# A change to a kernel

A Trainium2 kernel in raw Bass. Each change is traced through the code before it is run; then its result is given, and at the end why.

## The inputs

From the reference program:

~~~python
kernel_name = 'mk_decoder_preln_d4_seqx_r8_9e159d'
~~~

The reference program's inputs, by name, type and shape:

~~~text
x: float32 [8, 256, 128]
ctx_1024: float32 [8, 64, 128]
mask_1xSxS2_if1: int32 [1, 256, 64]
L0_attn_Wq: float32 [128, 128]
L0_attn_Wk: float32 [128, 128]
L0_attn_Wv: float32 [128, 128]
L0_attn_Wo: float32 [128, 128]
L0_attn_norm_w: float32 [16]
L0_xattn_Wq: float32 [128, 128]
L0_xattn_bq: float32 [128]
L0_xattn_Wk: float32 [128, 128]
L0_xattn_bk: float32 [128]
L0_xattn_Wv: float32 [128, 128]
L0_xattn_bv: float32 [128]
L0_xattn_Wo: float32 [128, 128]
L0_xattn_bo: float32 [128]
L0_ffn_weight: float32 [128, 128]
L0_ffn_bias: float32 [128]
L1_attn_W_kv: float32 [128, 32]
L1_attn_g_kv: float32 [32]
L1_attn_W_kdec: float32 [32, 128]
L1_attn_W_vdec: float32 [32, 128]
L1_attn_W_q: float32 [128, 64]
L1_attn_W_qdec: float32 [64, 128]
L1_attn_W_krope: float32 [128, 512]
L1_attn_W_qrope: float32 [64, 512]
L1_attn_W_o: float32 [128, 128]
L1_ffn_centroids: float32 [16, 128]
L1_ffn_expert_biases: float32 [16]
L1_ffn_Wr: float32 [16, 128, 128]
L1_ffn_br: float32 [16, 128]
L1_ffn_Ws: float32 [2, 128, 128]
L1_ffn_bs: float32 [2, 128]
L2_attn_q_proj_weight: float32 [128, 128]
L2_attn_k_proj_weight: float32 [128, 128]
L2_attn_v_proj_weight: float32 [128, 128]
L2_attn_o_proj_weight: float32 [128, 128]
L2_xattn_Wq: float32 [128, 128]
L2_xattn_bq: float32 [128]
L2_xattn_Wk: float32 [128, 128]
L2_xattn_bk: float32 [128]
L2_xattn_Wv: float32 [128, 128]
L2_xattn_bv: float32 [128]
L2_xattn_Wo: float32 [128, 128]
L2_xattn_bo: float32 [128]
L2_ffn_router_w: float32 [64, 128]
L2_ffn_e_bias: float32 [64]
L2_ffn_gate_w: float32 [64, 128, 64]
L2_ffn_up_w: float32 [64, 128, 64]
L2_ffn_down_w: float32 [64, 64, 128]
L2_ffn_sh_gate_w: float32 [128, 256]
L2_ffn_sh_up_w: float32 [128, 256]
L2_ffn_sh_down_w: float32 [256, 128]
L3_attn_wq: float32 [128, 128]
L3_attn_wk: float32 [128, 128]
L3_attn_wv: float32 [128, 128]
L3_attn_wo: float32 [128, 128]
L3_attn_norm1_w: float32 [128]
L3_attn_norm2_w: float32 [128]
L3_attn_w1: float32 [512, 128]
L3_attn_w2: float32 [128, 512]
L3_attn_w3: float32 [512, 128]
L3_xattn_Wq: float32 [128, 128]
L3_xattn_bq: float32 [128]
L3_xattn_Aq: float32 [16, 128]
L3_xattn_Bq: float32 [128, 16]
L3_xattn_Wf: float32 [256, 128]
L3_xattn_bf: float32 [256]
L3_xattn_Af: float32 [16, 128]
L3_xattn_Bf: float32 [256, 16]
L3_xattn_Wp: float32 [128, 128]
L3_xattn_bp: float32 [128]
L3_xattn_Ap: float32 [16, 128]
L3_xattn_Bp: float32 [128, 16]
L3_ffn_Wr: float32 [8, 128]
L3_ffn_W1: float32 [8, 512, 128]
L3_ffn_b1: float32 [8, 512]
L3_ffn_W2: float32 [8, 128, 512]
L3_ffn_b2: float32 [8, 128]
~~~

## The kernel

This version passes the check below. Parts that the changes do not touch are left out, as marked.

~~~python
from contextlib import ExitStack, contextmanager
import numpy as np
import concourse.bass as bass
from concourse import mybir
F32 = mybir.dt.float32
F32R = mybir.dt.float32r
BF16 = mybir.dt.bfloat16
I32 = mybir.dt.int32
ALU = mybir.AluOpType
ACT = mybir.ActivationFunctionType
X = mybir.AxisListType.X
ds = bass.ds
P = 128
B = 8
S = 256
T = S // P
TILES = B * T
C = 64
NEG = -1.0e30
LN_EPS = 1e-5
class Steps:
    def __init__(self, eng, sem, turn, per_turn):
        self.eng, self.sem, self.turn, self.per_turn, self.n = eng, sem, turn, per_turn, 0
# ... lines 24 to 26 left out
    def settle(self):
        self.eng.wait_ge(self.sem, self.turn * self.per_turn + self.n)
# ... lines 29 to 34 left out
        def sem(what):
            sems.append(own.enter_context(nc.semaphore(f"{name}_{what}")))
            return sems[-1]
# ... lines 38 to 45 left out
def inverse_root(own, v, y, a):
    dve = own.eng
# ... lines 48 to 59 left out
def norm_scales(dve, net, sem):
    own = Steps(dve, sem, 0, NORM_STEPS)
    st = net.stats
    half, d = net.norm_a[:], net.norm_b[:]
    own.done(dve.tensor_tensor(half, st[:, :, 1], st[:, :, 4], ALU.add))
# ... lines 65 to 67 left out
    own.done(dve.tensor_scalar(net.mean[:], half, 0.5, None, ALU.mult))
# ... lines 69 to 81 left out
def residual(own, net, b, y, tiles=T):
    dve = own.eng
    rows = net.x[:, ds(b * tiles, tiles), :]
    own.done(dve.tensor_tensor(rows, rows, y, ALU.add))
# ... lines 86 to 89 left out
def linear_attention(nc, net):
    H, D, G = 8, 16, 2
    J = H // G
# ... lines 93 to 95 left out
    with layer(nc, "l0a") as (sem, sb):
# ... lines 97 to 99 left out
        kT = sb("kT", [P, G, S])
        qT = sb("qT", [P, G, J, S])
        v1 = sb("v1", [P, T, H, 32])
# ... lines 103 to 110 left out
        cleared = sem("cleared")
# ... lines 112 to 127 left out
        with nc.Block() as block:
            @block.gpsimd
            def _(pool):
                pool.memset(qT[:], 0.0).then_inc(cleared, 1)
                pool.memset(v1[:], 0.0).then_inc(cleared, 1)
                pool.wait_ge(cleared, 2)
                pool.memset(v1[:, :, :, D:D + 1], 1.0).then_inc(cleared, 1)
            @block.tensor
            def _(pe):
                pe.wait_ge(net.loaded["L0_attn"], 16)
                pe.wait_ge(net.loaded["consts"], 16)
                with pe.Fori(0, B) as b:
# ... lines 140 to 153 left out
                    for i, (k, q) in enumerate(((0, 0), (1, 1), (0, 1))):
                        for g in range(G):
                            last = pe.matmul(ps[:, s_bank[i] + g, :], kT[:, g, k * P:(k + 1) * P],
                                             qT[:, g, :, q * P:(q + 1) * P], start=True, stop=True)
# ... lines 158 to 160 left out
                    for g in range(G):
                        for k in range(T):
                            for j in range(J):
# ... lines 164 to 168 left out
                                last = pe.matmul(out, v1[:, k, hd, :], rhs, start=(k == 0), stop=(k == T - 1))
# ... lines 170 to 185 left out
            def _(act):
                act.wait_ge(cleared, 3)
                with act.Fori(0, B) as b:
                    act.wait_ge(hT_psum, b + 1)
                    act.copy(hT[:], hT_ps).then_inc(hT_ready, 1)
                    act.wait_ge(qkv_psum, b + 1)
                    for j in range(J):
                        rows = slice(32 * j, 32 * j + 32)
                        act.copy(qT[rows, :, j, :], q_ps[rows, :].rearrange("p (g s) -> p g s", g=G)).then_inc(q_ready, 1)
                    act.wait_ge(s_psum, 3 * b + 3)
                    act.copy(sT[:, :, P:S], bank_pair(s_bank[2])).then_inc(s_full, 1)
                    act.wait_ge(o_psum, b + 1)
                    act.copy(oT[:], o_ps).then_inc(oT_ready, 1)
# ... lines 199 to 201 left out
                    act.copy(onT[:], onT_ps).then_inc(onT_ready, 1)
            @block.vector
            def _(dve):
# ... lines 205 to 207 left out
                dve.wait_ge(cleared, 3)
                norm_scales(dve, net, norm_step)
                dve.wait_ge(norm_step, NORM_STEPS)
                with dve.Fori(0, B) as b:
# ... lines 212 to 214 left out
                    dve.tensor_copy(kT[:].rearrange("p g s -> p (g s)"), k_ps).then_inc(kv_ready, 1)
                    dve.tensor_copy(v1[:, :, :, 0:D], v_ps.rearrange("p (t h d) -> p t h d", t=T, h=H)).then_inc(kv_ready, 1)
                    for i, at in enumerate((0, S)):
                        dve.wait_ge(s_psum, 3 * b + i + 1)
                        dve.tensor_tensor(sT[:, :, at:at + P], bank_pair(s_bank[i]),
                                          tril_kq.unsqueeze(1).to_broadcast([P, H, P]), ALU.mult).then_inc(s_diag, 1)
# ... lines 221 to 228 left out
                    own.done(dve.tensor_tensor(o[:], ov[:, :, 0:D], rden[:].unsqueeze(2).to_broadcast([P, T * H, D]), ALU.mult))
# ... lines 230 to 236 left out
                    own.done(dve.tensor_tensor(sq[:], o[:], var[:].unsqueeze(2).to_broadcast([P, T * H, D]), ALU.mult))
                    own.settle()
                    dve.tensor_tensor(o[:], sq[:], w["norm_w"].unsqueeze(1).to_broadcast([P, T * H, D]), ALU.mult).then_inc(on_ready, 1)
# ... lines 240 to 242 left out
H16, D8 = 16, 8
PAIRS = H16 // 2
SLOT = P // 2
def in_turn(eng, steps):
    def turn(b, behind=True, ahead=True):
        for lead, step in steps:
            if (lead < 0 and not behind) or (lead > 0 and not ahead):
                continue
            step(b + lead)
    for lead, step in steps:
        if lead > 0:
            step(0)
    turn(0, behind=False)
    with eng.Fori(1, B - 1) as b:
        turn(b)
    turn(B - 1, ahead=False)
    for lead, step in steps:
        if lead < 0:
            step(B - 1)
def is_first(b):
    return isinstance(b, int) and b == 0
def split_maxima(dve, b, nmax, nrest, mparts, m_step, m_ready):
    dve.tensor_copy(mparts[:, :, 0:H16], nmax[:]).then_inc(m_ready, 1)
    dve.wait_ge(m_ready, 3 * b + 1)
    dve.tensor_tensor(nrest[:], nmax[:], mparts[:, :, 0:H16], ALU.subtract).then_inc(m_step, 1)
    dve.wait_ge(m_step, b + 1)
    dve.tensor_copy(mparts[:, :, H16:2 * H16], nrest[:]).then_inc(m_ready, 1)
    dve.wait_ge(m_ready, 3 * b + 2)
    dve.tensor_tensor(mparts[:, :, 2 * H16:3 * H16], nrest[:], mparts[:, :, H16:2 * H16], ALU.subtract).then_inc(m_ready, 1)
class SplitProjections:
    dtype = BF16
    expands = 0
    scale = D8 ** -0.5
    K_PARTS, Q_PARTS = ((0, 0, 3), (1, 3, 6), (2, 6, 8)), ((0, 0, 8), (1, 1, 8), (2, 2, 6))
    def __init__(self, net, name, sem, sb, ps):
# ... lines 278 to 289 left out
        self.tok = sb("tok", [P, 2, T * H16, SLOT], BF16)
        self.h_ready, self.hT_psum, self.hT_ready = sem("h_ready"), sem("hT_psum"), sem("hT_ready")
        self.wait_slot = None
        self.qk_psum, self.v_psum, self.v_ready = sem("qk_psum"), sem("v_psum"), sem("v_ready")
# ... lines 294 to 296 left out
        self.tok_psum, self.chunks = None, 2
# ... lines 298 to 315 left out
    def act_input(self, act, b):
        act.wait_ge(self.hT_psum, b + 1)
        act.copy(self.hT[:], self.hT_ps).then_inc(self.hT_ready, 1)
    def act_values(self, act, b):
        act.wait_ge(self.v_psum, b + 1)
        act.wait_ge(self.v_ready, b)
        act.copy(self.v[:], self.v_ps).then_inc(self.v_taken, 1)
    def dve_input(self, dve, b):
        normalise(dve, self.net, b, self.h, self.h_ready)
    def dve_split(self, dve, b):
# ... lines 326 to 328 left out
        if self.rope:
            qk = self.qk_ps.rearrange("p (n t c) -> p n t c", n=2, t=T)
            for t in range(T):
                own.done(dve.tensor_tensor(self.qk[:, :, t, :], qk[:, :, t, :],
                                           self.w["cos"][:, t * P:(t + 1) * P].unsqueeze(1).to_broadcast([P, 2, P]), ALU.mult))
# ... lines 334 to 336 left out
            for e in range(2):
                own.done(dve.tensor_tensor(rot[:, :, :, e], swapped[:, :, :, 1 - e],
                                           sines[:, :, e].unsqueeze(1).to_broadcast([P, 2, T * P // 2]), ALU.mult))
# ... lines 340 to 353 left out
        dve.wait_ge(self.tok_psum, self.chunks * b)
        for n, places in enumerate((self.Q_PARTS, self.K_PARTS)):
            for i, at, _ in places:
                part = self.part[:, i, n, :].rearrange("p (h d) -> p h d", d=D8)
                slots8 = self.tok[:, n, :, :].rearrange("p h (c d) -> p h c d", d=D8)
# ... lines 359 to 363 left out
                dve.tensor_copy(dst, part.unsqueeze(2).to_broadcast([P, T * H16, reps, D8])).then_inc(self.tok_ready, 1)
    TOK_PARTS = 6
def self_attention(nc, net, name, Projections, finish, finish_steps, before=None):
# ... lines 367 to 369 left out
    with layer(nc, name) as (sem, sb):
        prep = Projections(net, name, sem, sb, ps)
        norm_step, cleared = sem("norm_step"), sem("cleared")
        dt = prep.dtype
        qT = sb("qT", [P, PAIRS, S], dt)
        kT = sb("kT", [P, PAIRS, 2, S], dt)
        v1 = sb("v1", [P, T, H16, 32])
        pT0 = sb("pT0", [P, H16, S])
        pT1 = sb("pT1", [P, H16, P])
        nmax = sb("nmax", [P, T, H16])
        nrest = sb("nrest", [P, T, H16])
        mparts = sb("mparts", [P, T, P], BF16)
        mT = sb("mT", [P, S], BF16)
        oT = sb("oT", [P, 4, S])
        rden = sb("rden", [P, T * H16, 1])
        o = sb("o", [P, T * H16, D8])
        onT = sb("onT", [P, S])
        inverted = sem("inverted")
        tok_psum, operands = sem("tok_psum"), sem("operands")
        prep.tok_psum = tok_psum
        assert prep.chunks == 2 * (2 if dt == F32 else 1)
        s1_psum, s1_read, m_step, m_ready = sem("s1_psum"), sem("s1_read"), sem("m_step"), sem("m_ready")
        mT_psum, mT_ready, s2_psum, s2_read = sem("mT_psum"), sem("mT_ready"), sem("s2_psum"), sem("s2_read")
        o_psum, oT_ready, oTT_psum, on_ready = sem("o_psum"), sem("oT_ready"), sem("oTT_psum"), sem("on_ready")
        onT_psum, onT_ready, y_psum, tail_step = sem("onT_psum"), sem("onT_ready"), sem("y_psum"), sem("tail_step")
        def slot(i):
            return ps[:, 2 * (i % 2):2 * (i % 2) + 2, :]
        wide = 2 if dt == F32 else 1
        o_ps = ps[:, 4:6, :].rearrange("p a (g s) -> p (a g) s", s=S)
        mT_ps = ps[:, 5, :].bitcast(BF16)[:, 0:S]
        oTT_ps = ps[:, 4:6, :]
        onT_ps, y_ps = ps[:, 6, 0:S], ps[:, 6, S:S + T * P]
        n_chunks = 2 * wide
        def chunk(i):
            per = wide
# ... lines 405 to 410 stand in the diff
                pool.memset(kT[:], 0.0).then_inc(cleared, 1)
                pool.memset(v1[:], 0.0).then_inc(cleared, 1)
                pool.memset(mparts[:], 0.0).then_inc(cleared, 1)
                pool.wait_ge(cleared, 3)
                pool.memset(v1[:, :, :, D8:D8 + 1], 1.0).then_inc(cleared, 1)
                if prep.expands:
                    prep.pool_clear(pool)
# ... lines 418 to 427 stand in the diff
                def last_exponentials(b, i):
                    if not is_first(b):
                        pe.wait_ge(s2_read, 6 * b - 1 + i)
                prep.wait_slot = lambda _, b, i: last_exponentials(b, i)
                def operand_turn(b):
                    pe.wait_ge(prep.tok_ready, prep.TOK_PARTS * (b + 1))
                    for i in range(n_chunks):
                        n, g0, pairs = chunk(i)
                        out = slot(i).rearrange("p a c -> p (a c)").bitcast(dt)
                        if i < 2:
                            if prep.expands:
                                pe.wait_ge(prep.r_read, 4 * b + 2 * i + 2)
# ... lines 440 to 446 stand in the diff
                                last = pe.transpose(out[:, g * S + t * P:g * S + (t + 1) * P],
                                                    pair.rearrange("p h c -> p (h c)"), ident if dt == F32 else ident_bf)
# ... lines 449 to 455 stand in the diff
                        for a in range(2):
                            out = slot(i)[:, a, :]
                            if i < 2:
                                for c in range(2):
                                    g = 4 * i + 2 * a + c
                                    pe.matmul(out[:, c * S:(c + 1) * S], qT[:, g, 0:P], kT[:, g, :, 0:P],
                                              start=(c == 0), stop=False)
                                last = pe.matmul(out, ident_bf, net.late_keys[:], start=False, stop=True)
                            else:
                                g = 2 * (i - 2) + a
                                pe.matmul(out, qT[:, g, P:S], kT[:, g, :, :], start=True, stop=False)
                                last = pe.matmul(out.rearrange("p (j s) -> p j s", j=2)[:, :, P:S], ident_bf,
                                                 net.late_keys[:, 0:S].rearrange("p (j s) -> p j s", j=2), start=False, stop=True)
# ... lines 469 to 473 left out
                        if not last_batch and i == 3:
                            prep.pe_input(pe, b + 1)
                        if not last_batch and i == 5:
                            prep.pe_project(pe, b + 1)
                def value_turn(b):
                    if not is_first(b):
                        pe.wait_ge(tail_step, finish_steps * (b - 1))
                    prep.pe_values(pe, b)
                def exponent_turn(b):
# ... lines 483 to 488 left out
                    for i in range(6):
# ... lines 490 to 493 left out
                        for a in range(2):
                            out = slot(i)[:, a, :]
                            if i < 4:
                                g = 2 * i + a
                                for j in range(2):
                                    pe.matmul(out[:, j * S:(j + 1) * S], kT[:, g, j, 0:P], qT[:, g, :], start=(j == 0), stop=False)
# ... lines 500 to 502 left out
                            else:
                                for c in range(4):
                                    hd = 8 * (i - 4) + 4 * a + c
                                    pe.matmul(out[:, c * P:(c + 1) * P], kT[:, hd // 2, hd % 2, P:S], qT[:, hd // 2, P:S], start=(c == 0), stop=False)
# ... lines 507 to 509 left out
                def output_group(b, g):
                    if g == 0:
                        pe.wait_ge(s2_read, 6 * (b + 1))
                        pe.wait_ge(prep.v_ready, b + 1)
                    for k in range(T):
                        for j in range(4):
                            hd = 4 * g + j
                            if k == 0:
                                out, rhs = o_ps[32 * j:32 * j + 32, g, :], pT0[:, hd, :]
                            else:
                                out, rhs = o_ps[32 * j:32 * j + 32, g, P:S], pT1[:, hd, :]
                            last = pe.matmul(out, v1[:, k, hd, :], rhs, start=(k == 0), stop=(k == T - 1))
                    if g == 3:
                        last.then_inc(o_psum, 1)
                def last_output_turn(b):
                    if isinstance(b, int) and b == B - 1:
                        for g in range(4):
                            output_group(b, g)
                def rows_turn(b):
                    pe.wait_ge(oT_ready, b + 1)
                    for t in range(T):
# ... lines 531 to 542 stand in the diff
                    last.then_inc(y_psum, 1)
                prep.pe_input(pe, 0)
# ... lines 545 to 564 stand in the diff
                    for i in range(6):
                        act.wait_ge(s2_psum, 6 * b + i + 1)
                        if i < 4:
                            out, shape = pT0[:, 4 * i:4 * i + 4, :], 2
                        else:
                            out, shape = pT1[:, 8 * (i - 4):8 * (i - 4) + 8, :], 4
                        act.activation(out, slot(i).rearrange("p a (h s) -> p (a h) s", h=shape), ACT.Exp,
                                       scale=prep.scale).then_inc(s2_read, 1)
                def output_turn(b):
                    act.wait_ge(o_psum, b + 1)
                    act.copy(oT[:], o_ps).then_inc(oT_ready, 1)
                def final_turn(b):
                    act.wait_ge(onT_psum, b + 1)
                    act.copy(onT[:], onT_ps).then_inc(onT_ready, 1)
# ... lines 579 to 585 stand in the diff
                dve.wait_ge(cleared, 4)
                if prep.expands:
                    dve.wait_ge(prep.tok_clear, 2)
                norm_scales(dve, net, norm_step)
                if before:
# ... lines 591 to 596 stand in the diff
                        else:
                            out, shape = nmax[:, 1, 4 * (i - 2):4 * (i - 2) + 4], 2
                        dve.tensor_reduce(out, slot(i).rearrange("p a (h s) -> p (a h) s", h=shape), X, ALU.max,
                                          negate=True).then_inc(s1_read, 1)
                    dve.wait_ge(s1_read, 6 * (b + 1))
                    split_maxima(dve, b, nmax, nrest, mparts, m_step, m_ready)
                def rows_turn(b):
                    dve.wait_ge(oTT_psum, b + 1)
                    ov = oTT_ps.rearrange("p t (h e) -> p (t h) e", e=32)
                    dve.reciprocal(rden[:], ov[:, :, D8:D8 + 1]).then_inc(inverted, 1)
                    dve.wait_ge(inverted, b + 1)
                    dve.tensor_tensor(o[:], ov[:, :, 0:D8], rden[:].to_broadcast([P, T * H16, D8]), ALU.mult).then_inc(on_ready, 1)
                def final_turn(b):
                    dve.wait_ge(y_psum, b + 1)
# ... lines 611 to 619 stand in the diff
    dve = own.eng
    x2 = net.x[:, ds(b * T, T), :]
    own.done(dve.tensor_tensor(x2, x2, y, ALU.add))
    own.settle()
    own.done(dve.tensor_tensor(x2, x2, bias.unsqueeze(1).to_broadcast([P, T, P]), ALU.add))
    own.settle()
    for t in range(T):
        own.done(dve.bn_stats(net.stats[:, ds(b * T + t, 1), :], net.x[:, ds(b * T + t, 1), :]))
def cross_attention(nc, net, name):
    w = net.weights[name]
    lora = "Aq" in w
    scale = D8 ** -0.5
    R = 16
    ident, ident_bf = net.ident, net.ident_bf
    ps = net.psum
    with layer(nc, name) as (sem, sb):
        norm_step, cleared = sem("norm_step"), sem("cleared")
        h, hT = sb("h", [P, T, P]), sb("hT", [P, S])
        low = sb("low", [R, B * C])
        qT = sb("qT", [P, S])
        kT = sb("kT", [P, B * C])
        v = sb("v", [P, B, P])
        kb = sb("kb", [P, H16, C])
        vb = sb("vb", [P, PAIRS, 32])
        pT = sb("pT", [P, PAIRS, S])
        nmax, nrest = sb("nmax", [P, T, H16]), sb("nrest", [P, T, H16])
# ... lines 646 to 648 left out
        o = sb("o", [P, T * PAIRS, 2, D8])
        onT = sb("onT", [P, S])
        k_psum, k_ready, v_psum, v_ready = sem("k_psum"), sem("k_ready"), sem("v_psum"), sem("v_ready")
# ... lines 652 to 660 left out
        def slot(i):
            return ps[:, 2 * i:2 * i + 2, :]
# ... lines 663 to 668 left out
        with nc.Block() as block:
            @block.gpsimd
            def _(pool):
                pool.memset(vb[:], 0.0).then_inc(cleared, 1)
                pool.memset(mparts[:], 0.0).then_inc(cleared, 1)
                pool.wait_ge(cleared, 2)
                pool.memset(vb[0:C, :, 2 * D8:2 * D8 + 1], 1.0).then_inc(cleared, 1)
                pool.memset(vb[C:P, :, 2 * D8 + 1:2 * D8 + 2], 1.0).then_inc(cleared, 1)
                def keys_turn(b):
                    pool.wait_ge(s2_psum, 2 * b)
                    pool.wait_ge(vb_ready, 2 * b)
                    pool.tensor_tensor(kb[:], kT[:, ds(b * C, C)].unsqueeze(1).to_broadcast([P, H16, C]),
                                       net.head_rows.unsqueeze(2).to_broadcast([P, H16, C]), ALU.mult).then_inc(kb_ready, 1)
                def values_turn(b):
                    pool.wait_ge(o_psum, b)
                    pool.wait_ge(kb_ready, b + 1)
                    for j in range(2):
                        pool.wait_ge(vb_ready, 2 * b + j)
                        rows = slice(C * j, C * j + C)
                        pool.tensor_copy(vb[rows, :, D8 * j:D8 * j + D8],
                                         v[rows, ds(b, 1), :].rearrange("p a (g j d) -> p (a g) j d", j=2, d=D8)[:, :, j, :]).then_inc(vb_ready, 1)
                pool.wait_ge(k_ready, 1)
                pool.wait_ge(v_ready, B)
                in_turn(pool, [(0, values_turn), (1, keys_turn)])
            @block.tensor
            def _(pe):
# ... lines 695 to 702 left out
                for b in range(B):
                    if b >= 2:
                        pe.wait_ge(v_ready, b - 1)
# ... lines 706 to 725 left out
                def score_turn(b):
# ... lines 727 to 729 left out
                    for t in range(T):
                        for a in range(2):
                            masked = lora and t == 0
                            last = pe.matmul(slot(t)[:, a, :], qT[:, t * P:(t + 1) * P], kb[:, 8 * a:8 * a + 8, :], start=True, stop=not masked)
                            if masked:
                                last = pe.matmul(slot(t)[:, a, :], ident_bf, net.late_context[:], start=False, stop=True)
                        last.then_inc(s1_psum, 1)
                def exponent_turn(b):
# ... lines 738 to 742 left out
                    for i in range(2):
                        for a in range(2):
                            out = slot(i)[:, a, :]
                            for c in range(2):
                                g = 4 * i + 2 * a + c
                                half = out[:, c * S:(c + 1) * S]
                                pe.matmul(half, kb[:, 2 * g:2 * g + 2, :], qT[:], start=(c == 0), stop=False)
                                last = pe.matmul(half, net.of_pair[:, g, :], mT[:], start=False, stop=(c == 1 and not lora))
# ... lines 751 to 767 left out
                def final_turn(b):
                    pe.wait_ge(on_ready, b + 1)
                    pe.wait_ge(tail_step, final_steps * b)
                    for t in range(T):
                        last = pe.transpose(onT_ps[:, t * P:(t + 1) * P],
                                            o[:, t * PAIRS:(t + 1) * PAIRS, :, :].rearrange("p g j d -> p (g j d)"), ident)
                    last.then_inc(onT_psum, 1)
                    pe.wait_ge(onT_ready, b + 1)
                    if lora:
                        pe.matmul(low_y_ps, w["Ap"], onT[:], start=True, stop=True).then_inc(lowy_psum, 1)
                        pe.wait_ge(lowy_ready, b + 1)
                    for t in range(T):
                        out = y_ps[:, t * P:(t + 1) * P]
                        last = pe.matmul(out, onT[:, t * P:(t + 1) * P], w["Wo"], start=True, stop=not lora)
                        if lora:
                            last = pe.matmul(out, low[:, S + t * P:S + (t + 1) * P], w["Bp"], start=False, stop=True)
                    last.then_inc(y_psum, 1)
                in_turn(pe, [(0, score_turn), (-1, output_turn), (0, exponent_turn), (-1, rows_turn),
                             (1, input_turn), (-1, final_turn), (1, query_turn)])
            @block.scalar
            def _(act):
                act.wait_ge(net.loaded[name], 16)
                act.wait_ge(cleared, 4)
                if lora:
# ... lines 792 to 794 left out
                    for j in range(2):
                        last = act.copy(net.low2[:, :, j * C:(j + 1) * C], low[:].rearrange("p (b c) -> p b c", c=C))
                    last.then_inc(low_ready, 1)
                act.wait_ge(k_psum, 1)
                act.activation(kT[:], ps[:, 1, :], ACT.Identity, bias=w["bk"]).then_inc(k_ready, 1)
                def input_turn(b):
                    act.wait_ge(hT_psum, b + 1)
                    act.copy(hT[:], hT_ps).then_inc(hT_ready, 1)
                def query_turn(b):
# ... lines 804 to 807 left out
                    act.activation(qT[:], q_ps, ACT.Identity, bias=w["bq"]).then_inc(q_ready, 1)
                def exponent_turn(b):
                    act.wait_ge(mT_psum, b + 1)
                    act.copy(mT[:], mT_ps).then_inc(mT_ready, 1)
                    for i in range(2):
                        act.wait_ge(s2_psum, 2 * b + i + 1)
                        act.activation(pT[:, 4 * i:4 * i + 4, :], slot(i).rearrange("p a (c s) -> p (a c) s", c=2), ACT.Exp,
                                       scale=scale).then_inc(s2_read, 1)
                def output_turn(b):
                    act.wait_ge(o_psum, b + 1)
                    act.copy(oT[:], o_ps).then_inc(oT_ready, 1)
                def final_turn(b):
                    act.wait_ge(onT_psum, b + 1)
                    act.copy(onT[:], onT_ps).then_inc(onT_ready, 1)
                    if lora:
                        act.wait_ge(lowy_psum, b + 1)
                        act.mul(low[:, S:2 * S], low_y_ps, 1.0 / R).then_inc(lowy_ready, 1)
                in_turn(act, [(-1, output_turn), (0, exponent_turn), (1, input_turn), (-1, final_turn), (1, query_turn)])
            @block.vector
            def _(dve):
                dve.wait_ge(net.loaded[name], 16)
                dve.wait_ge(cleared, 4)
                norm_scales(dve, net, norm_step)
                for b in range(B):
                    dve.wait_ge(v_psum, b + 1)
                    dve.tensor_tensor(v[:, b, :], ps[:, 3 + b % 2, 0:P], w["bv"], ALU.add).then_inc(v_ready, 1)
                def input_turn(b):
                    normalise(dve, net, b, h, h_ready)
                def score_turn(b):
                    for t in range(T):
                        dve.wait_ge(s1_psum, T * b + t + 1)
                        dve.tensor_reduce(nmax[:, t, :], slot(t).rearrange("p a (h c) -> p (a h) c", c=C), X, ALU.max,
# ... lines 840 to 842 left out
                def rows_turn(b):
                    dve.wait_ge(oTT_psum, b + 1)
                    ov = oTT_ps.rearrange("p (g e) -> p g e", e=32)
                    dve.reciprocal(rden[:], ov[:, :, 2 * D8:2 * D8 + 2]).then_inc(inverted, 1)
                    dve.wait_ge(inverted, b + 1)
                    dve.tensor_tensor(o[:], ov[:, :, 0:2 * D8].rearrange("p g (j d) -> p g j d", j=2),
                                      rden[:].unsqueeze(3).to_broadcast([P, T * PAIRS, 2, D8]), ALU.mult).then_inc(on_ready, 1)
                def final_turn(b):
                    dve.wait_ge(y_psum, b + 1)
                    own = Steps(dve, tail_step, b, final_steps)
                    residual_biased(own, net, b, y_ps.rearrange("p (t d) -> p t d", t=T), w["bo"])
                    own.close()
                in_turn(dve, [(0, score_turn), (1, input_turn), (-1, rows_turn), (-1, final_turn)])
# ... lines 856 to 864 left out
class Router:
# ... lines 866 to 903 left out
    def take_first(self, own, seen, left, n, width):
        dve = own.eng
# ... lines 906 to 916 left out
    def shifts(self, dve, b, logits):
# ... lines 918 to 921 left out
        if self.bias is not None:
            dve.tensor_tensor(raw, logits, self.bias.unsqueeze(1).to_broadcast([P, T, self.E]), ALU.add).then_inc(self.raw_ready, 1)
# ... lines 924 to 927 left out
    def vector(self, dve, b):
# ... lines 929 to 932 left out
        if self.groups:
            dve.wait_ge(self.scored, b + 1)
            own.done(dve.tensor_tensor(seen, scores, self.bias.unsqueeze(1).to_broadcast([P, T, E]), ALU.add))
# ... lines 936 to 949 left out
            own.done(dve.tensor_tensor(grouped, grouped, self.open[:].unsqueeze(3).to_broadcast([P, T, self.groups, width]), ALU.mult))
            own.settle()
            own.done(dve.tensor_tensor(grouped, grouped, self.shut[:].unsqueeze(3).to_broadcast([P, T, self.groups, width]), ALU.add))
            own.settle()
        else:
# ... lines 955 to 957 left out
            own.done(dve.tensor_tensor(seen, scores, self.total[:].unsqueeze(2).to_broadcast([P, T, E]), ALU.mult))
# ... lines 959 to 965 left out
        if self.normed is not None:
# ... lines 967 to 972 left out
            dve.tensor_tensor(self.weights[:], self.weights[:], self.total[:].unsqueeze(2).to_broadcast([P, T, E]),
# ... lines 974 to 987 left out
def mixture(nc, net, name, E=0, take=0, groups=0, normed=None, M=1, kind="gated", shared=0, rows=None):
# ... lines 989 to 994 left out
    def chunk(c):
        return slice(c * CHUNK, (c + 1) * CHUNK)
    with layer(nc, name) as (sem, sb):
# ... lines 998 to 1016 left out
        with nc.Block() as block:
# ... lines 1018 to 1041 left out
            def _(pe):
# ... lines 1043 to 1061 left out
                in_turn(pe, [(1, rows_turn)] + [(0, weights_turn)] * bool(E))
            @block.scalar
            def _(act):
                def rows_turn(b):
# ... lines 1066 to 1069 left out
                    act.copy(hT[:], hT_ps).then_inc(hT_ready, 1)
                    if E:
                        router.scalar(act, b, logits)
                def weights_turn(b):
                    act.wait_ge(wT_psum, b + 1)
                    act.copy(wT[:, ds(b * S, S)], wT_ps).then_inc(wT_ready, 1)
                in_turn(act, [(1, rows_turn)] + [(0, weights_turn)] * bool(E))
            @block.vector
            def _(dve):
                dve.wait_ge(net.loaded[name], 16)
                if rows:
                    rows.scales(dve, norm_step)
# ... lines 1082 to 1140 left out
        with nc.Block() as block:
# ... lines 1142 to 1162 left out
            def _(pe):
# ... lines 1164 to 1168 left out
                def up(s, operands, c, wait):
# ... lines 1170 to 1178 left out
                def down(s, operands, c, start, stop):
                    pe.wait_ge(operands_there, s + 1)
                    product(pe, ps[:, c, :], operands[-1], [t[:, c, :] for t in hiddens], start, stop).then_inc(down_done, 1)
# ... lines 1182 to 1218 left out
            def all_steps(eng, step, loaded=(), split_next=None, close=None):
# ... lines 1220 to 1226 left out
                if E:
                    def body(i, first, last):
                        n = 0
                        for k in range(2):
                            for sems, per in loaded:
                                eng.wait_ge(sems[k], per * (i + 1))
# ... lines 1233 to 1242 left out
            def high_split(eng, copy):
                def split_next(i, k):
                    eng.wait_ge(wt_loaded[k], 16 * (i + 1))
                    if not (is_first(i) and k == 0):
                        eng.wait_ge(down_done, fixed + (i * 2 + k - 1) * group_steps)
                    copy(wt_high[k][:], wt[k][:, 0:M * unit]).then_inc(wt_split[k], 1)
                return split_next
            def low_split(eng):
                def split_next(i, k):
                    eng.wait_ge(wt_split[k], 2 * i + 1)
                    eng.tensor_tensor(wt_low[k][:], wt[k][:, 0:M * unit], wt_high[k][:], ALU.subtract).then_inc(wt_split[k], 1)
# ... lines 1254 to 1256 left out
            def _(act):
                def high(s, c):
                    act.wait_ge(hidden_ready, s + 1)
                    act.copy(hid_high[:, c, :], hidden[:, c, :]).then_inc(hid_high_ready, 1)
# ... lines 1261 to 1276 left out
            def _(dve):
# ... lines 1278 to 1292 left out
                def gelu_step(s, c, k, m, n):
                    dve.wait_ge(act_ready, s + 1)
                    dve.tensor_tensor(hidden[:, c, :], act_out[:, c, :], spread[k][:, chunk(c)], ALU.mult).then_inc(hidden_ready, 1)
                def linear_step(s, c, k, m, n):
                    if n >= 4:
                        dve.wait_ge(down_done, s - 3)
                    if k is None:
                        dve.tensor_scalar(hidden[:, c, :], hT_all[:, chunk(c)], 1.0 / shared, None, ALU.mult).then_inc(hidden_ready, 1)
                    else:
                        dve.tensor_tensor(hidden[:, c, :], hT_all[:, chunk(c)], spread[k][:, chunk(c)], ALU.mult).then_inc(hidden_ready, 1)
# ... lines 1303 to 1313 left out
            def _(pool):
                if gated and E:
                    pool.wait_ge(act_ready, fixed)
                    def body(i, first, last):
                        n = 0
                        for k in range(2):
                            pool.wait_ge(spread_loaded[k], 16 * per_group * (i + 1))
                            for m in range(M):
                                for c in range(CHUNKS):
                                    pool.wait_ge(act_ready, fixed + i * turn + n + 1)
                                    pool.tensor_tensor(hidden[:, c, :], act_out[:, c, :], spread[k][:, chunk(c)], ALU.mult).then_inc(hidden_ready, 1)
# ... lines 1325 to 1339 left out
        with nc.Block() as block:
# ... lines 1341 to 1348 left out
            def _(act):
                for c in range(CHUNKS):
                    if kind == "linear":
                        act.activation(yT[:, c, :], ps[:, c, :], ACT.Identity, bias=shared_bias[:]).then_inc(yT_ready, 1)
                    else:
                        act.copy(yT[:, c, :], ps[:, c, :]).then_inc(yT_ready, 1)
# ... lines 1355 to 1371 left out
def whole_cross(nc, net, name):
# ... lines 1373 to 1377 left out
    with layer(nc, name) as (sem, sb):
        norm_step = sem("norm_step")
        h, hT = sb("h", [P, T, P]), sb("hT", [P, S])
        qT = sb("qT", [P, S]) if projected else hT
        kT = sb("kT", [P, B * C]) if projected else net.ctxT
# ... lines 1383 to 1390 left out
        k_psum, k_ready, v_psum, v_ready, mask_ready = sem("k_psum"), sem("k_ready"), sem("v_psum"), sem("v_ready"), sem("mask_ready")
# ... lines 1392 to 1399 left out
        with nc.Block() as block:
            @block.gpsimd
            def _(pool):
                if projected:
                    pool.wait_ge(v_ready, B)
# ... lines 1405 to 1408 left out
            def _(pe):
                if projected:
                    pe.wait_ge(net.loaded[name], 16)
                    pe.matmul(ps[:, 6, :], w["Wk"], net.ctxT[:], start=True, stop=True).then_inc(k_psum, 1)
                    for b in range(B):
                        if b >= 2:
                            pe.wait_ge(v_ready, b - 1)
                        pe.matmul(ps[0:C, 3 + b % 2, 0:P], net.ctxT[:, b * C:(b + 1) * C], w["Wv"], start=True, stop=True).then_inc(v_psum, 1)
                    pe.wait_ge(v_ready, B)
# ... lines 1418 to 1427 left out
                def score_turn(b):
# ... lines 1429 to 1447 left out
                def final_turn(b):
                    if projected:
                        pe.wait_ge(oT_ready, b + 1)
                        for t in range(T):
                            last = pe.matmul(y_ps[:, t * P:(t + 1) * P], oT[:, t * P:(t + 1) * P], w["Wo"], start=True, stop=True)
                        last.then_inc(y_psum, 1)
                in_turn(pe, [(0, score_turn), (-1, probs_turn), (1, input_turn), (-1, output_turn), (1, query_turn), (-1, final_turn)])
            @block.scalar
            def _(act):
                if projected:
                    act.wait_ge(net.loaded[name], 16)
                    act.wait_ge(k_psum, 1)
                    act.activation(kT[:], ps[:, 6, :], ACT.Identity, bias=w["bk"]).then_inc(k_ready, 1)
                def input_turn(b):
                    act.wait_ge(hT_psum, b + 1)
                    act.wait_ge(s_psum, b)
                    act.copy(hT[:], hT_ps).then_inc(hT_ready, 1)
                def query_turn(b):
                    if projected:
                        act.wait_ge(q_psum, b + 1)
                        act.activation(qT[:], q_ps, ACT.Identity, bias=w["bq"]).then_inc(q_ready, 1)
                def score_turn(b):
# ... lines 1470 to 1472 left out
                def probs_turn(b):
                    act.wait_ge(pT_psum, b + 1)
                    act.copy(pT[:], pT_ps).then_inc(pT_ready, 1)
                def final_turn(b):
                    if projected:
                        act.wait_ge(o_psum, b + 1)
                        act.copy(oT[:], o_ps).then_inc(oT_ready, 1)
                in_turn(act, [(-1, probs_turn), (1, input_turn), (-1, final_turn), (1, query_turn), (0, score_turn)])
            @block.vector
            def _(dve):
                norm_scales(dve, net, norm_step)
                if projected:
# ... lines 1485 to 1489 left out
                    for b in range(B):
                        dve.wait_ge(v_psum, b + 1)
                        dve.tensor_tensor(v[:, b, :], ps[0:C, 3 + b % 2, 0:P], w["bv"][0:C], ALU.add).then_inc(v_ready, 1)
# ... lines 1493 to 1495 left out
                def score_turn(b):
# ... lines 1497 to 1509 left out
                def normed_turn(b):
# ... lines 1511 to 1513 left out
                    dve.tensor_tensor(p[:], p[:], total[:].unsqueeze(2).to_broadcast([P, T, C]), ALU.mult).then_inc(p_normed, 1)
                def final_turn(b):
                    own = Steps(dve, tail_step, b, tail_steps)
                    dve.wait_ge(y_psum, b + 1)
                    rows = y_ps.rearrange("p (t d) -> p t d", t=T)
                    if projected:
                        residual_biased(own, net, b, rows, w["bo"])
                    else:
                        residual(own, net, b, rows)
                    own.close()
# ... lines 1524 to 1539 left out
def quantised_linear(nc, net):
# ... lines 1541 to 1544 left out
    with layer(nc, "L0_ffn") as (sem, sb):
# ... lines 1546 to 1560 left out
        with nc.Block() as block:
# ... lines 1562 to 1577 left out
            def _(act):
                with act.Fori(0, B) as b:
                    act.wait_ge(hqT_psum, b + 1)
                    act.copy(hqT[:], hqT_ps).then_inc(hqT_ready, 1)
# ... lines 1582 to 1620 left out
class LowRankProjections:
    dtype = F32
    expands = 1
    Q_RANK, KV_RANK, ROPE = 64, 32, 32
# ... lines 1625 to 1628 left out
    def __init__(self, net, name, sem, sb, ps):
# ... lines 1630 to 1643 left out
        self.v_psum, self.v_ready, self.step = sem("v_psum"), sem("v_ready"), sem("prep_step")
        self.v, self.v_taken = sb("v", [P, T * P]), sem("v_taken")
        self.tok_ready, self.tok_clear, self.qk_read = sem("tok_ready"), sem("tok_clear"), sem("qk_read")
        self.tok_psum = None
# ... lines 1648 to 1686 left out
    def act_input(self, act, b):
        act.wait_ge(self.hT_psum, b + 1)
        act.wait_ge(self.r_psum, T * b)
        act.copy(self.hT[:], self.hT_ps).then_inc(self.hT_ready, 1)
    def act_expand(self, act, b):
        act.wait_ge(self.cT_psum, b + 1)
        act.copy(self.cT[:], self.cT_ps).then_inc(self.cT_ready, 1)
    def act_values(self, act, b):
        act.wait_ge(self.v_psum, b + 1)
        act.wait_ge(self.v_ready, b)
        act.copy(self.v[:], self.v_ps).then_inc(self.v_taken, 1)
    def dve_input(self, dve, b):
        normalise(dve, self.net, b, self.h, self.h_ready)
# ... lines 1700 to 1715 left out
    def dve_expand(self, dve, b):
        half = self.ROPE // 2
        dve.wait_ge(self.tok_psum, self.chunks * b)
        dve.wait_ge(self.qk_psum, b + 1)
        dve.tensor_copy(self.tok[:, :, :, 0:D8], self.qk_ps.rearrange("p (n h d) -> p n h d", n=2, d=D8)).then_inc(self.qk_read, 1)
        for t in range(T):
            dve.wait_ge(self.r_psum, T * b + t + 1)
            cos = self.w["cos"][:, t * self.ROPE:(t + 1) * self.ROPE]
            sin = self.w["sin"][:, t * self.ROPE:(t + 1) * self.ROPE]
            raw = self.ps[:, 2 * t:2 * t + 2, :].rearrange("p n (h d) -> p n h d", d=self.ROPE)
            for n in range(2):
                dve.tensor_tensor(self.tok[:, n, t * H16:(t + 1) * H16, D8:D8 + self.ROPE], raw[:, n],
                                  cos.unsqueeze(1).to_broadcast([P, H16, self.ROPE]), ALU.mult).then_inc(self.qk_read, 1)
            if t == 0:
                dve.wait_ge(self.tok_ready, self.TOK_PARTS * b)
            for to, source in ((0, half), (half, 0)):
                last = dve.tensor_tensor(self.rot[:, :, t, :, to:to + half], raw[:, :, :, source:source + half],
                                         sin[:, to:to + half].unsqueeze(1).unsqueeze(1).to_broadcast([P, 2, H16, half]), ALU.mult)
                last.then_inc(self.r_read, 1)
            dve.wait_ge(self.qk_read, 5 * b + 3 + 2 * t)
            dve.wait_ge(self.r_read, 4 * b + 2 + 2 * t)
            dve.sem_inc(self.rotated, 1)
def l1_attention(nc, net):
    self_attention(nc, net, "L1_attn", LowRankProjections, residual, RESIDUAL_STEPS)
class NormedProjections(SplitProjections):
# ... lines 1741 to 1757 left out
    def dve_input(self, dve, b):
        normalise(dve, self.net, b, self.plain, self.plain_step)
        dve.wait_ge(self.plain_step, T * (b + 1))
        for t in range(T):
            dve.scalar_tensor_tensor(self.h[:, t, :], self.plain[:, t, :], self.net.root2[:, ds(b * T + t, 1)], self.w["norm1_w"],
                                     ALU.mult, ALU.mult).then_inc(self.h_ready, 1)
# ... lines 1764 to 1776 left out
class SecondNorm:
# ... lines 1778 to 1800 left out
    def rows(self, dve, b, h, ready):
# ... lines 1802 to 1805 left out
def l3_attention(nc, net):
    self_attention(nc, net, "L3_attn", NormedProjections, kept_rows, KEPT_STEPS,
                   before=lambda dve, prep, sem: prep.before(dve, sem))
# ... lines 1809 to 1815 left out
def prologue(nc, net, held):
# ... lines 1817 to 1829 left out
    with layer(nc, "prologue") as (sem, sb):
        moments, made, ctx_loaded, ctx_psum, ctx_ready = sem("moments"), sem("made"), sem("ctx_loaded"), sem("ctx_psum"), sem("ctx_ready")
        with nc.Block() as block:
# ... lines 1833 to 1837 left out
            def _(pool):
                pool.wait_ge(net.loaded["consts"], 16)
                pool.tensor_copy(net.ident_bf, consts["ident"]).then_inc(made, 1)
                for wide, field, times in ((net.late_keys, "late_keys", 4), (net.early_queries, "early_queries", 4),
                                           (net.late_context, "late_context", 8), (net.early_rows, "early_rows", 2)):
                    n = consts[field].shape[1]
                    pool.tensor_copy(wide[:].rearrange("p (g s) -> p g s", s=n),
                                     consts[field].unsqueeze(1).to_broadcast([P, times, n])).then_inc(made, 1)
                pool.tensor_copy(net.of_head[:], consts["of_head"].unsqueeze(2).to_broadcast([P, 16, P])).then_inc(made, 1)
                pool.tensor_copy(net.of_pair[:].rearrange("p g (j c) -> p (g j) c", j=2),
                                 consts["of_head"].unsqueeze(2).to_broadcast([P, 16, C])).then_inc(made, 1)
# ... lines 1849 to 1856 left out
            def _(act):
                act.wait_ge(ctx_psum, 1)
                act.copy(net.ctxT[:], net.psum[:, 0, :]).then_inc(ctx_ready, 1)
                act.wait_ge(ctx_ready, 1)
                for j in range(2):
                    act.copy(net.ctxT2[:, :, j * C:(j + 1) * C], net.ctxT[:].rearrange("p (b c) -> p b c", c=C)).then_inc(ctx_ready, 1)
# ... lines 1863 to 1867 left out
def program(nc, inputs, fields, out, names=tuple(LAYERS)):
    with ExitStack() as held:
# ... lines 1870 to 1885 left out
        for name in packs:
            width = inputs[name].shape[1]
            tiles[name] = held.enter_context(nc.sbuf_tensor(f"w_{name}", [P, width], F32))
# ... lines 1889 to 1898 left out
        for half in range(2):
            nc.sync.dma_start(net.x[:, half * B:(half + 1) * B, :], x_dram[:, half * B:(half + 1) * B, :]).then_inc(net.loaded["x"], 16)
# ... lines 1901 to 1917 left out
def placed(w, row, rows=P):
# ... lines 1919 to 2000 left out
def expert_layouts(a, name):
    if name == "L1_ffn":
        return a["L1_ffn_Wr"].transpose(2, 0, 1)
    if name == "L2_ffn":
        E, D, H = a["L2_ffn_gate_w"].shape
# ... lines 2006 to 2045 left out
~~~

## The check

Each version is built for the chip and then run in the instruction-level simulator with its race detector on. The run must end, and the outputs must be finite and agree with the reference within bounds. A version can fail by a data race, a semaphore race, a deadlock, NaN or inf, wrong values, a read of memory that it has not written, or a refusal by the build. The simulator fills memory that was never written with NaN and refuses most reads of bytes that still belong to an earlier tile.

## Change 1, to the kernel above

~~~diff
--- before.py
+++ after.py
@@ -405,6 +405,17 @@
             n, part = i // per, i % per
             pairs = PAIRS // per
             return n, part * pairs, pairs
+        def copy_operands(eng, copy, b, j):
+            for i in range(n_chunks):
+                n, g0, pairs = chunk(i)
+                src = slot(i).rearrange("p a c -> p (a c)").bitcast(dt)[:, 0:pairs * S].rearrange("p (g s) -> p g s", g=pairs)
+                eng.wait_ge(tok_psum, n_chunks * b + i + 1)
+                if n == 0:
+                    half = slice(j * pairs // 2, (j + 1) * pairs // 2)
+                    copy(qT[:, g0:g0 + pairs, :][:, half, :], src[:, half, :]).then_inc(operands, 1)
+                else:
+                    rows = slice(j * SLOT, (j + 1) * SLOT)
+                    copy(kT[rows, g0:g0 + pairs, j, :], src[rows]).then_inc(operands, 1)
         with nc.Block() as block:
             @block.gpsimd
             def _(pool):
@@ -418,10 +429,11 @@
                 with pool.Fori(0, B) as b:
                     if prep.expands:
                         prep.pool_add(pool, b)
-                    pool.wait_ge(cleared, 4)
                     pool.wait_ge(prep.v_taken, b + 1)
                     pool.wait_ge(o_psum, b)
-                    pool.tensor_copy(v1[:, :, :, 0:D8], prep.v[:].rearrange("p (t h d) -> p t h d", t=T, h=H16)).then_inc(prep.v_ready, 1)
+                    pool.wait_ge(cleared, 4)
+                    pool.tensor_tensor(v1[:, :, :, 0:D8], prep.v[:].rearrange("p (t h d) -> p t h d", t=T, h=H16),
+                                       v1[:, :, :, D8:D8 + 1].to_broadcast([P, T, H16, D8]), ALU.mult).then_inc(prep.v_ready, 1)
             @block.tensor
             def _(pe):
                 pe.wait_ge(net.loaded[name], 16)
@@ -440,7 +452,7 @@
                             else:
                                 last_exponentials(b, i)
                         else:
-                            pe.wait_ge(operands, n_chunks * b + i - 1)
+                            pe.wait_ge(operands, 2 * (n_chunks * b + i - 1))
                         for g in range(pairs):
                             for t in range(T):
                                 pair = prep.tok[:, n, t * H16 + 2 * (g0 + g):t * H16 + 2 * (g0 + g) + 2, :]
@@ -449,7 +461,7 @@
                         last.then_inc(tok_psum, 1)
                 def score_turn(b):
                     last_batch = isinstance(b, int) and b == B - 1
-                    pe.wait_ge(operands, n_chunks * (b + 1))
+                    pe.wait_ge(operands, 2 * n_chunks * (b + 1))
                     for i in range(6):
                         if i >= 2:
                             pe.wait_ge(s1_read, 6 * b + i - 1)
@@ -531,12 +543,13 @@
                         for g in range(4):
                             last = pe.transpose(oTT_ps[:, t, g * P:(g + 1) * P], oT[:, g, t * P:(t + 1) * P], ident)
                     last.then_inc(oTT_psum, 1)
-                def final_turn(b):
+                def columns_turn(b):
                     pe.wait_ge(on_ready, b + 1)
                     for t in range(T):
                         last = pe.transpose(onT_ps[:, t * P:(t + 1) * P],
                                             o[:, t * H16:(t + 1) * H16, :].rearrange("p h d -> p (h d)"), ident)
                     last.then_inc(onT_psum, 1)
+                def final_turn(b):
                     pe.wait_ge(onT_ready, b + 1)
                     for t in range(T):
                         last = pe.matmul(y_ps[:, t * P:(t + 1) * P], onT[:, t * P:(t + 1) * P], w["Wo"], start=True, stop=True)
@@ -545,20 +558,10 @@
                 prep.pe_project(pe, 0)
                 in_turn(pe, [(0, score_turn), (-1, last_output_turn), (0, exponent_turn),
                              (-1, rows_turn)] + [(1, lambda b: prep.pe_expand(pe, b))] * prep.expands
-                             + [(1, operand_turn), (-1, final_turn)])
+                             + [(-1, columns_turn), (1, operand_turn), (-1, final_turn)])
             @block.scalar
             def _(act):
                 act.wait_ge(cleared, 4)
-                def operand_turn(b):
-                    for i in range(n_chunks):
-                        n, g0, pairs = chunk(i)
-                        src = slot(i).rearrange("p a c -> p (a c)").bitcast(dt)[:, 0:pairs * S].rearrange("p (g s) -> p g s", g=pairs)
-                        act.wait_ge(tok_psum, n_chunks * b + i + 1)
-                        if n == 0:
-                            act.copy(qT[:, g0:g0 + pairs, :], src).then_inc(operands, 1)
-                        else:
-                            act.copy(kT[0:SLOT, g0:g0 + pairs, 0, :], src[0:SLOT])
-                            act.copy(kT[SLOT:P, g0:g0 + pairs, 1, :], src[SLOT:P]).then_inc(operands, 1)
                 def exponent_turn(b):
                     act.wait_ge(mT_psum, b + 1)
                     act.copy(mT[:], mT_ps).then_inc(mT_ready, 1)
@@ -579,7 +582,7 @@
                 in_turn(act, [(0, lambda b: prep.act_values(act, b)),
                               (1, lambda b: prep.act_input(act, b)), (-1, output_turn), (0, exponent_turn)]
                              + [(1, lambda b: prep.act_expand(act, b))] * prep.expands
-                             + [(1, operand_turn), (-1, final_turn)])
+                             + [(-1, final_turn), (1, lambda b: copy_operands(act, act.copy, b, 0))])
             @block.vector
             def _(dve):
                 dve.wait_ge(net.loaded[name], 16)
@@ -591,6 +594,8 @@
                     before(dve, prep, sem("before_step"))
                 def score_turn(b):
                     for i in range(6):
+                        if i == 2 and not (isinstance(b, int) and b == B - 1):
+                            prep.dve_input(dve, b + 1)
                         dve.wait_ge(s1_psum, 6 * b + i + 1)
                         if i < 2:
                             out, shape = nmax[:, 0, 8 * i:8 * i + 8], 4
@@ -611,9 +616,11 @@
                     own = Steps(dve, tail_step, b, finish_steps)
                     finish(own, net, b, y_ps.rearrange("p (t d) -> p t d", t=T))
                     own.close()
-                in_turn(dve, [(1, lambda b: prep.dve_input(dve, b)), (0, score_turn),
+                prep.dve_input(dve, 0)
+                in_turn(dve, [(0, score_turn),
                               (1, lambda b: prep.dve_split(dve, b)), (-1, rows_turn)]
-                             + [(1, lambda b: prep.dve_expand(dve, b))] * prep.expands + [(-1, final_turn)])
+                             + [(1, lambda b: prep.dve_expand(dve, b))] * prep.expands
+                             + [(1, lambda b: copy_operands(dve, dve.tensor_copy, b, 1)), (-1, final_turn)])
 def l2_attention(nc, net):
     self_attention(nc, net, "L2_attn", SplitProjections, residual, RESIDUAL_STEPS)
 def residual_biased(own, net, b, y, bias):
~~~

### Trace

**Step 1. The hunks in order.**
- New `copy_operands(eng, copy, b, j)`: reads `slot(i)` (banks 0-1 or 2-3), writes half of `qT` or 64 rows of `kT`, increments `operands` once per chunk per engine.
- Pool loop: the `tensor_copy` into `v1[..., 0:D8]` becomes a multiply by column `D8`; the `cleared` wait moves down.
- PE waits on `operands` are doubled, in `operand_turn` and `score_turn`.
- PE `final_turn` is split; `columns_turn` (writing `onT_ps`, bank 6) goes before `operand_turn`.
- ACT: its `operand_turn` is removed; `final_turn` now precedes `copy_operands(..., 0)`.
- DVE: `prep.dve_input(dve, b + 1)` moves into `score_turn` at `i == 2`, with `dve_input(dve, 0)` in front; `copy_operands(..., 1)` is added before `final_turn`.

**Step 2. Bank sharing between ACT and DVE.** Do both read one bank and quadrant at the same time? For n = 0 with F32, `wide` = 2, `pairs` = 4. Half 0 is pairs 0-1, 2·256·4 = 2048 bytes, the slot's first bank; half 1 is its second. With BF16, `pairs` = 8 and each half is 4·256·2 = 2048 bytes, again one bank each. For n = 1, `rows` is 0:64 against 64:128, so quadrants 0-1 against 2-3. The Trainium skill's PSUM page says that two engines collide per bank and quadrant, reads included, and that different quadrants are clean. Within one chunk the split is safe. Both operands start at partition 0 or 64, and the DVE copy has one PSUM input.

**Step 3. Destinations.** ACT writes `kT[0:64, ..., 0, :]` and DVE `kT[64:128, ..., 1, :]`, as the removed copies did; the zeros elsewhere come from pool's `memset(kT)`. Both engines wait `cleared` 4. The two halves of `qT` cover 0:2 and 2:4 of each group of four (F32), or 0:4 and 4:8 of eight (BF16). Nothing is left unwritten.

**Step 4. Pool multiply.** Is column 8 written before it is read? `pool.memset(v1[:, :, :, D8:D8 + 1], 1.0)` brings `cleared` to 4, and `pool.wait_ge(cleared, 4)` precedes the multiply. Input column 8 and output columns 0:8 are disjoint, all operands are in SBUF, and the factor is 1.0, so values are kept. The waits on `v_taken` and `o_psum` remain.

**Step 5. The doubled count in `operand_turn`.** The line `pe.wait_ge(operands, 2 * (n_chunks * b + i - 1))` is in the branch for `i >= 2`. With BF16, `n_chunks` = 2 and the branch is never taken. `LowRankProjections` has `dtype = F32`, so L1 has `n_chunks` = 4.

L1, b = 0:
- i = 0: transposes into slot 0 (banks 0-1); `tok_psum` = 1.
- i = 1: transposes into slot 1 (banks 2-3); `tok_psum` = 2. Neither trip waits on `operands`.
- i = 2: `slot(2)` is slot 0 again; the wait is `operands >= 2`.

The intended meaning is ACT's and DVE's copies of chunk 0. Can other increments give 2? ACT needs only `tok_psum >= 1` and `tok_psum >= 2` for chunks 0 and 1. Both are issued without any wait for DVE. ACT alone can therefore finish chunks 0 and 1 and bring `operands` to 2 while DVE has not read bank 1 for chunk 0. Equally, DVE alone can give both.

Is there a line tying ACT's chunk 1 to DVE's chunk 0? ACT's only waits in `copy_operands` are on `tok_psum`. PE's second chunk waits `prep.r_read` at 4b + 4, which comes from `dve_expand`, earlier in DVE's queue than its copies; it does not include a copy. Nothing ties them.

**Step 6. What follows the wait.** After an early pass PE's transposes for chunk 2 write slot 0, both banks, while DVE may still read pairs 2-3 of chunk 0 from bank 1. That would be a PSUM conflict and a wrong `qT`.

i = 3 waits for 2·2 = 4. ACT's chunks 0, 1, 2 plus DVE's chunk 0 make 4 without DVE's chunk 1, so the same fault reaches slot 1.

A middle trip, b = 4, i = 2, waits 2·(16 + 1) = 34: the base is 32 after `score_turn`'s full wait, and again any two of four possible increments meet it. The last operand turn, b = 7, i = 2, waits 58 over a base of 56 in the same way.

**Step 7. The wait in `score_turn`.** `2 * n_chunks * (b + 1)` is 8 at b = 0 in L1, exactly all the increments issued so far, since the next `tok_psum` comes only later on PE. It needs every copy, so this one is sound; for BF16 it is 4 and also sound.

**Step 8. Deadlock from the new order.** PE runs `columns_turn(b-1)`, `operand_turn(b+1)`, `final_turn(b-1)`. ACT runs `final_turn(b-1)`, needing `onT_psum` from the columns, before its copies. DVE runs `rows_turn(b-1)`, which gives `on_ready`, then `dve_expand`, the copies, then `final_turn` on `y_psum`. Each wait looks to something earlier in the other queue, so no cycle appears in the printed lines.

**Step 9. Moved `dve_input`.** In `score_turn` PE passes i = 3 with `s1_read >= 6b + 2`, which DVE reaches by its reductions 0 and 1, before `dve_input(b + 1)`. PE then calls `prep.pe_input(pe, b + 1)` after its i = 3 products, and DVE has produced `h` without needing those. The bodies of `normalise` and `pe_input` are left out; the printed order shows no cycle.

**Step 10. Bank 6.** `columns_turn(b)` overwrites `onT_ps` after `on_ready` b + 1. DVE issues `rows_turn(b)` after `final_turn(b-1)`, which reads `y_ps` and ends in `own.close()`. ACT's previous `onT` read was awaited by PE through `onT_ready`. No new exposure is shown here; other users of bank 6 lie in left-out lines.

**Step 11. Weighing.** The certain fault in structure is L1's partial waits on `operands`, a count shared by two unordered engines: whichever schedule occurs, different sets of increments can meet `>= 2`. The data conflict on slot 0 comes after that wait and depends on one engine lagging. The forecast is that the race detector stops first on the semaphore, at chunk 2 of L1's first operand turn, with a data race on banks 0-1 as the next likeliest report.

Verdict before the run: it fails with a semaphore race (chance of passing: 6 in 100).

### Result

The version failed with a semaphore race.

~~~text
SemaphoreRace: DVE (I-2105) increments semaphore 198:L1_attn_operands from 2 to 3 and is not ordered after PE (I-1166)'s wait for it >= 2, which can be met by Activation (I-1876) (incremented it to 2) and also by this update: on hardware the wait may pass after either.
~~~

## Trying a fix

Step 5 found it: Activation I-1876 brings L1_attn_operands to 2, DVE I-2105 takes it to 3, and PE I-1166 wants 2, its chunk-2 wait. Step 6's trip i = 3 shares it. Each copying engine needs its own count, with PE waiting on both.

~~~diff
--- before.py
+++ after.py
@@ -386,5 +386,5 @@
         onT = sb("onT", [P, S])
         inverted = sem("inverted")
-        tok_psum, operands = sem("tok_psum"), sem("operands")
+        tok_psum, operands = sem("tok_psum"), (sem("operands0"), sem("operands1"))
         prep.tok_psum = tok_psum
         assert prep.chunks == 2 * (2 if dt == F32 else 1)
@@ -413,8 +413,8 @@
                 if n == 0:
                     half = slice(j * pairs // 2, (j + 1) * pairs // 2)
-                    copy(qT[:, g0:g0 + pairs, :][:, half, :], src[:, half, :]).then_inc(operands, 1)
+                    copy(qT[:, g0:g0 + pairs, :][:, half, :], src[:, half, :]).then_inc(operands[j], 1)
                 else:
                     rows = slice(j * SLOT, (j + 1) * SLOT)
-                    copy(kT[rows, g0:g0 + pairs, j, :], src[rows]).then_inc(operands, 1)
+                    copy(kT[rows, g0:g0 + pairs, j, :], src[rows]).then_inc(operands[j], 1)
         with nc.Block() as block:
             @block.gpsimd
@@ -453,5 +453,6 @@
                                 last_exponentials(b, i)
                         else:
-                            pe.wait_ge(operands, 2 * (n_chunks * b + i - 1))
+                            for copied in operands:
+                                pe.wait_ge(copied, n_chunks * b + i - 1)
                         for g in range(pairs):
                             for t in range(T):
@@ -462,5 +463,6 @@
                 def score_turn(b):
                     last_batch = isinstance(b, int) and b == B - 1
-                    pe.wait_ge(operands, 2 * n_chunks * (b + 1))
+                    for copied in operands:
+                        pe.wait_ge(copied, n_chunks * (b + 1))
                     for i in range(6):
                         if i >= 2:
~~~

Each count now has one incrementing engine, so at b = 0, i = 2 a value of 1 on both means that chunk 0 is copied by both, and later increments follow the counted ones in queue order. One more semaphore per layer is needed. The likelier danger is a hidden second fault: bank 6 is written earlier by columns_turn, and left-out lines may place other tiles there. A pass is likelier than not. Chance of passing: 82 in 100.

The patched version passed the check.

The run confirms the separate counts: the race is gone and nothing behind it shows, in the simulator; the patched version was not run on a chip. The patch cures the fault, because PE now waits for one count from each engine. It adds no order beyond what the change intended, keeps both engines copying, and costs one more semaphore in each `self_attention` layer. The `score_turn` wait was already sound and only had to follow the split. No other printed place needs the same repair.

## Why change 1 failed

An increment that a wait did not count is safe if it is ordered after the wait or after the increments that were counted. One engine's copies, in its own queue order, meet this; two engines' copies on one count do not, where the wait is for only part of them and nothing orders one engine's copies after the other's. Before the change only ACT incremented `operands`. The rule rests on how semaphore waits are checked, the order on the code.

A chip would be harmed on an unlucky schedule: PE's next transposes overwrite `slot(0)` while DVE may still read its half. The Trainium skill's PSUM page says that a TensorE write and a VectorE read on one bank and quadrant at once raise `PSUM_COLLISION` with wrong data. Not run.

The trace in hindsight. The trace's forecast was right, and step 5 decided it. One sentence of step 5 is false as written: chunks 0 and 1 are not issued "without any wait for DVE", since in L1 PE waits before each for `prep.r_read`, which DVE's `dve_expand` raises. As the step then says of the second chunk, those waits include no copy, so its conclusion holds.

Step 6's data conflict was not reported, as the check stopped earlier; the patched version waits for both halves and does not have it. The pass settles, for the simulator, the doubts in steps 8, 9 and 10, since the repair touches only the semaphore and its waits. Steps 9 and 10 rested partly on left-out lines (`normalise`, `pe_input`, other users of bank 6).

To carry over. When a copy is split over two engines that increment one semaphore, check every wait for a partial count: if one engine can run a chunk ahead, its increments can stand in for the other's. A semaphore for each engine cures this, as can an order between the two engines' increments.
